# A change to a kernel

A Trainium2 kernel in raw Bass. Each change is traced through the code before it is run; then its result is given, and at the end why.

## The inputs

From the reference program:

~~~python
kernel_name = 'mk_decoder_preln_d2_seqx_r8_c6e62e'
~~~

The reference program's inputs, by name, type and shape:

~~~text
x: float32 [32, 128, 128]
ctx_1024: float32 [32, 128, 128]
L0_attn_w_q: float32 [128, 128]
L0_attn_w_k: float32 [128, 128]
L0_attn_w_v: float32 [128, 128]
L0_attn_w_o: float32 [128, 128]
L0_attn_rel_bias_table: float32 [32, 16]
L0_xattn_Wq: float32 [1024, 128]
L0_xattn_bq: float32 [1024]
L0_xattn_Wk: float32 [1024, 128]
L0_xattn_bk: float32 [1024]
L0_xattn_Wv: float32 [1024, 128]
L0_xattn_bv: float32 [1024]
L0_xattn_Wo: float32 [128, 1024]
L0_xattn_bo: float32 [128]
L0_ffn_Wg: float32 [128, 8]
L0_ffn_bg: float32 [8]
L0_ffn_W1: float32 [8, 128, 512]
L0_ffn_b1: float32 [8, 512]
L0_ffn_W2: float32 [8, 512, 128]
L0_ffn_b2: float32 [8, 128]
L0_ffn_gamma: float32 [128]
L0_ffn_beta: float32 [128]
L1_attn_w_q: float32 [1024, 128]
L1_attn_w_kv: float32 [128, 128]
L1_attn_w_out: float32 [128, 1024]
L1_attn_ln_g: float32 [128]
L1_attn_ln_b: float32 [128]
L1_attn_lno_g: float32 [128]
L1_attn_lno_b: float32 [128]
L1_xattn_Wq: float32 [128, 128]
L1_xattn_bq: float32 [128]
L1_xattn_Wk: float32 [128, 128]
L1_xattn_bk: float32 [128]
L1_xattn_Wv: float32 [128, 128]
L1_xattn_bv: float32 [128]
L1_xattn_Wo: float32 [128, 128]
L1_xattn_bo: float32 [128]
L1_ffn_expert_sel: float32 [64, 128]
L1_ffn_keys: float32 [64, 128, 128]
L1_ffn_values: float32 [64, 128, 128]
~~~

## The kernel

This version passes the check below. Parts that the changes do not touch are left out, as marked.

~~~python
from collections import namedtuple
from contextlib import ExitStack, contextmanager
import numpy as np
import concourse.bass as bass
from concourse import mybir
# ... lines 6 to 11 stand in the diff
ACT = mybir.ActivationFunctionType
AX_X = mybir.AxisListType.X
P = 128
NSEQ = 32
H = 16
DH = P // H
HG = 4
NG = H // HG
REP = 4
VW = 32
HID = 1024
HC = HID // P
EPS = 1e-5
# ... lines 25 to 28 left out
        self.sem = [nc.alloc_semaphore(f"{phase_name}_{name}_{s}") for s in range(slots)]
        self.per_turn, self.credit = per_turn, credit
    def at(self, turn, item=0):
        return turn * self.per_turn + (item + 1 + self.credit)
@contextmanager
def phase(nc):
    before = nc.snapshot_sems()
# ... lines 36 to 47 left out
def open_stages(eng, *opened):
    for stage in opened:
        for s in stage.sem:
            eng.sem_inc(s, stage.credit)
class Steps:
    def __init__(self, eng, sem, turn=0, per_turn=0):
        self.eng, self.sem, self.turn, self.per_turn, self.n, self.base = eng, sem, turn, per_turn, 0, 0
# ... lines 55 to 58 left out
    def after(self, n=None):
# ... lines 60 to 71 left out
    for engine, stage, length, follows in tasks:
# ... lines 73 to 75 left out
        at = first = max([0] + [end[f] for f in follows])
# ... lines 77 to 99 left out
def run(eng, order, turns, stages, steps=None, per_turn=0):
    def call(name, s, i, group):
        stages[name](s, i) if group is None else stages[name](s, i, group)
    for name, s, late, group in order:
        if not late:
            call(name, s, 0, group)
    with eng.Fori(1, turns) as i:
        if steps:
            steps.enter(i - 1, per_turn)
        for name, s, late, group in order:
            call(name, s, i - 1 if late else i, group)
    if steps:
        steps.leave(turns - 1)
    for name, s, late, group in order:
        if late:
            call(name, s, turns - 1, group)
def norm_stats(dve, steps, gate, x, stat, mom, done):
    steps.mark(dve.bn_stats(stat, x))
    steps.after()
    dve.sem_inc(gate, 1)
    steps.mark(dve.bn_aggr(mom, stat))
    steps.after()
    dve.tensor_scalar(mom[:, 1:2], mom[:, 1:2], EPS, None, ALU.add).then_inc(done, 1)
# ... lines 123 to 125 left out
def layer0_attention(nc, a, xres, scratch):
    SL = 4
    TURNS = NSEQ // SL
    PERIOD = 14.5
    LATENCY = 0.3
    with phase(nc) as ctx:
        def sb(name, shape, dt=F32):
            return ctx.enter_context(nc.sbuf_tensor(name, shape, dt))
        def sem(name):
            return nc.alloc_semaphore(name)
# ... lines 136 to 153 left out
        rstd = sb("rstd", [P, SL])
        xn, xt = sb("xn", [P, SL, P]), sb("xt", [P, SL, P])
# ... lines 156 to 158 left out
        nmx, eh = sb("nmx", [P, SL, H]), sb("eh", [P, SL, H * P])
        pt = sb("pt", [P, SL, H * P])
        rcp = sb("rcp", [P, SL, H])
        ao, aot = sb("ao", [P, SL, P]), sb("aot", [P, SL, P])
# ... lines 163 to 170 left out
        consts, consts_g, act_consts = sem("consts"), sem("consts_g"), sem("act_consts")
        vsteps, vgate, tgate = sem("vsteps"), sem("vgate"), sem("tgate")
        ctx_in = Stage(nc, "a0", "ctx_in", SL)
        t = stages(nc, "a0", SL, (
            "var", "rstd", "xn", "xt_ps", "xt", "v_ps", "v", "qk",
            "o_ps", "o", "ot_ps", "ao", "aot_ps", "aot", "x1_ps", "x1",
            "c_ps", "c", "g_ps", "g", "s_ps", "vo_ps", "e", "vo", "x2_ps", "colmax"), ("sh_ps", "nmx", "eh", "pt_ps", "pt"), ("qk_ps", "high"))
        def normed(n, before):
            return [("dve", ("norm", n), 0.75, before), ("pool", ("power", n), 0.5, [("dve", ("norm", n))]),
                    ("dve", ("centre", n), 0.3, [("pool", ("power", n))]),
                    ("pe", ("turn", n), 0.25, [("dve", ("centre", n))]),
                    ("act", ("turned", n), 0.2, [("pe", ("turn", n))])]
        order = timetable(
# ... lines 184 to 189 left out
            [task for g in range(NG) for task in (
                ("pe", ("scores", g), 0.7, [("dve", "split")] if g == 0 else [("act", "value")] if g == 1 else
                 [("act", ("exps", g - 2))]),
                ("dve", ("row_max", g), 0.65, [("pe", ("scores", g))]),
                ("act", ("exps", g), 1.1, [("dve", ("row_max", g))]))] +
            [task for g in range(NG) for task in (
                ("pe", ("turn_weights", g), 0.5,
                 [("act", ("exps", g)), ("act", ("exps", g + 2) if g < 2 else ("weights", g - 2))]),
                ("act", ("weights", g), 0.5, [("pe", ("turn_weights", g))]))] +
            [("pe", ("weigh", g), 0.45, [("act", ("weights", NG - 1))]) for g in range(NG)] +
            [("act", "heads", 0.5, [("pe", ("weigh", g)) for g in range(NG)]),
             ("pe", "turn_heads", 0.5, [("act", "heads")]),
             ("dve", "divide", 0.55, [("pe", "turn_heads")]),
             ("pe", "turn_out", 0.25, [("dve", "divide")]),
# ... lines 204 to 219 left out
        def _(sp):
# ... lines 221 to 239 left out
            open_stages(sp, ctx_in)
            with sp.Fori(0, TURNS) as i:
# ... lines 242 to 245 left out
        def _(pool):
            pool.memset(neghalf[:, :], -0.5).then_inc(consts_g, 1)
            pool.memset(ones[:, :], 1.0).then_inc(consts_g, 1)
            pool.memset(va[:, :, :, DH + 1:VW], 0.0).then_inc(consts_g, 1)
            pool.memset(va[:, :, :, DH:DH + 1], 1.0).then_inc(consts_g, 1)
            pool.wait_ge(consts_g, 4)
            open_stages(pool, t.rstd)
            def power(s, i, n):
                pool.wait_ge(t.var.sem[s], i * 2 + (n + 2))
                pool.tensor_tensor(rstd[:, s:s + 1], mom[:, s, 1:2], neghalf[:, :],
                                   ALU.pow).then_inc(t.rstd.sem[s], 1)
            run(pool, order["pool"], TURNS, {"power": power})
        @block.vector
        def _(dve):
            open_stages(dve, t.var, t.xn, t.qk, t.nmx, t.colmax, t.ao, t.vo, t.x1)
            dve.wait_ge(w_in, 16 * 18)
            dve.tensor_scalar(wq[:, :], wq[:, :], DH ** -0.5, None, ALU.mult).then_inc(consts, 1)
# ... lines 263 to 268 left out
            sc = 64 ** -0.5
            dve.wait_ge(fold_ps, 1)
            dve.wait_ge(consts_g, 4)
            dve.tensor_scalar(wqk[:, :], bank[1][0][:, 0:P], sc, None, ALU.mult).then_inc(fold_ready, 1)
            dve.tensor_scalar(ucol[:, :], bank[1][0][:, P:P + 1], sc, None, ALU.mult).then_inc(fold_ready, 1)
            dve.tensor_scalar(wr[:, :], ones[:, :], bank[1][0][:, P + 1:P + 2], sc, ALU.mult,
                              ALU.mult).then_inc(fold_ready, 1)
            dve.tensor_scalar(crow[:, :], ones[0:1, :], bank[1][1][0:1, P:P + 1], sc, ALU.mult,
                              ALU.mult).then_inc(fold_ready, 1)
# ... lines 278 to 281 left out
            def norm(s, i, n):
                if n:
                    dve.wait_ge(t.x1.sem[s], t.x1.at(i))
                dve.sem_inc(vgate, 1)
                steps.mark(dve.bn_stats(stat[:, s, :], xres[:, i * SL + s, :]))
                steps.after()
                dve.sem_inc(vgate, 1)
                steps.mark(dve.bn_aggr(mom[:, s, :], stat[:, s, :]))
                steps.after()
                dve.tensor_scalar(mom[:, s, 1:2], mom[:, s, 1:2], EPS, None,
                                  ALU.add).then_inc(t.var.sem[s], 1)
            def centre(s, i, n):
                dve.wait_ge(t.rstd.sem[s], i * 2 + (n + 2))
                dve.sem_inc(vgate, 1)
                dve.tensor_scalar(xn[:, s, :], xres[:, i * SL + s, :], mom[:, s, 0:1], rstd[:, s:s + 1],
                                  ALU.subtract, ALU.mult).then_inc(t.xn.sem[s], 1)
            def split(s, i):
                dve.wait_ge(t.high.sem[s], t.high.at(i, 0))
                dve.scalar_tensor_tensor(qs[:, s, :], qh[:, s, :], lowq[:, 0:1], bank[s][1][:, :],
                                         ALU.mult, ALU.add)
                dve.wait_ge(t.high.sem[s], t.high.at(i, 1))
                dve.scalar_tensor_tensor(ks[:, s, :], kh[:, s, :], lowk[:, 0:1], bank[s][0][:, :],
                                         ALU.mult, ALU.add).then_inc(t.qk.sem[s], 1)
            def row_max(s, i, g):
                dve.wait_ge(t.sh_ps.sem[s], t.sh_ps.at(i, g))
                dve.tensor_reduce(nmx[:, s, g * HG:(g + 1) * HG],
                                  bank[s][g % 2][:, :].rearrange("p (h k) -> p h k", h=HG),
                                  AX_X, ALU.max, negate=True).then_inc(t.nmx.sem[s], 1)
            def divide(s, i):
# ... lines 311 to 314 left out
                dve.tensor_tensor(ao[:, s, :].rearrange("p (h d) -> p h d", h=H), o[:, :, 0:DH],
                                  rcp[:, s, :].unsqueeze(2).to_broadcast([P, H, DH]),
                                  ALU.mult).then_inc(t.ao.sem[s], 1)
            def add1(s, i):
                dve.wait_ge(t.x1_ps.sem[s], t.x1_ps.at(i))
                dve.sem_inc(vgate, 1)
                dve.tensor_tensor(xres[:, i * SL + s, :], xres[:, i * SL + s, :], bank[s][1][:, 0:P],
                                  ALU.add).then_inc(t.x1.sem[s], 1)
            def col_max(s, i):
                dve.wait_ge(t.s_ps.sem[s], t.s_ps.at(i))
                dve.tensor_reduce(nmax[:, s:s + 1], bank[s][0][:, 0:P], AX_X, ALU.max,
                                  negate=True).then_inc(t.colmax.sem[s], 1)
            def scale_v(s, i):
# ... lines 328 to 331 left out
                dve.tensor_scalar(vo[:, s, :], bank[s][1][:, 0:P], einv[:, s:s + 1], None,
                                  ALU.mult).then_inc(t.vo.sem[s], 1)
            def add2(s, i):
                dve.wait_ge(t.x2_ps.sem[s], t.x2_ps.at(i))
                dve.sem_inc(vgate, 1)
                dve.tensor_tensor(xres[:, i * SL + s, :], xres[:, i * SL + s, :], bank[s][0][:, 0:P], ALU.add)
            run(dve, order["dve"], TURNS, {
                "norm": norm, "centre": centre, "split": split, "row_max": row_max,
                "divide": divide, "add1": add1, "col_max": col_max, "scale_v": scale_v, "add2": add2}, steps, SL * 6)
        @block.scalar
        def _(act):
            open_stages(act, t.xt, t.high, t.v, t.eh, t.pt, t.o, t.aot, t.c, t.g, t.e)
            act.wait_ge(consts_g, 4)
# ... lines 345 to 357 left out
            def exps(s, i, g):
                act.wait_ge(t.nmx.sem[s], t.nmx.at(i, g))
                for h in range(g * HG, (g + 1) * HG):
                    m = act.activation(eh[:, s, h * P:(h + 1) * P], bank[s][g % 2][:, h % HG * P:(h % HG + 1) * P],
                                       ACT.Exp, bias=nmx[:, s, h:h + 1])
# ... lines 363 to 383 left out
            run(act, order["act"], TURNS, {
                "turned": turned, "high": high, "value": value, "exps": exps, "weights": weights,
                "heads": heads, "out_turned": out_turned, "ctx_turned": ctx_turned, "keys": keys, "exp_cols": exp_cols})
        @block.tensor
        def _(pe):
            open_stages(pe, t.xt_ps, t.qk_ps, t.v_ps, t.sh_ps, t.pt_ps, t.o_ps, t.ot_ps, t.aot_ps,
# ... lines 390 to 409 left out
            pe.wait_ge(consts_g, 4)
            pe.wait_ge(bias_in, 32)
            def turn(s, i, n):
                pe.wait_ge(t.xn.sem[s], i * 2 + (n + 2))
                pe.transpose(bank[s][0][:, 0:P], xn[:, s, :], ident[:, :]).then_inc(t.xt_ps.sem[s], 1)
# ... lines 415 to 425 left out
            def scores(s, i, g):
                if g == 1:
                    pe.wait_ge(t.v.sem[s], t.v.at(i))
                    pe.sem_inc(tgate, 1)
                if g >= 2:
                    pe.wait_ge(t.eh.sem[s], t.eh.at(i, g - 2))
                    pe.sem_inc(tgate, 1)
# ... lines 433 to 465 left out
            def turn_out(s, i):
                pe.wait_ge(t.ao.sem[s], t.ao.at(i))
                pe.transpose(bank[s][0][:, 0:P], ao[:, s, :], ident[:, :]).then_inc(t.aot_ps.sem[s], 1)
# ... lines 469 to 499 left out
def normed_and_turned(nc, ctx, name, xres, xall, number_of_experts):
    TG = 4
    GROUPS = NSEQ // TG
    RING = 4
    PER_BANK = 512 // number_of_experts
    NL = -(-NSEQ // PER_BANK)
    def sb(n, shape, dt=F32):
        return ctx.enter_context(nc.sbuf_tensor(f"{name}_{n}", shape, dt))
    def sem(n):
        return nc.alloc_semaphore(f"{name}_{n}")
    ident, neghalf = sb("ident", [P, P]), sb("neghalf", [P, NSEQ])
    stat, mom, rstd = sb("stat", [P, NSEQ, 6]), sb("mom", [P, NSEQ, 2]), sb("rstd", [P, NSEQ])
    xn, xt = sb("xn", [P, NSEQ, P]), sb("xt", [P, NSEQ, P])
    turned = [ctx.enter_context(nc.psum_tensor(f"{name}_turned{b}", [P, 512], F32)) for b in range(RING)]
    logits = [ctx.enter_context(nc.psum_tensor(f"{name}_logits{b}", [P, 512], F32)) for b in range(NL)]
    w_in, pow_ready, stats_done, aggr_done, var_ready, rstd_ready, xn_ready = (
        sem("w_in"), sem("neghalf_ready"), sem("stats_done"), sem("aggr_done"), sem("var"), sem("rstd_ready"),
# ... lines 517 to 523 left out
    def pool_part(pool):
# ... lines 525 to 527 left out
        pool.tensor_tensor(rstd[:, :], mom[:, :, 1], neghalf[:, :], ALU.pow).then_inc(rstd_ready, 1)
    def dve_part(dve):
# ... lines 530 to 537 left out
        dve.tensor_scalar(mom[:, :, 1], mom[:, :, 1], EPS, None, ALU.add).then_inc(var_ready, 1)
# ... lines 539 to 576 left out
def layer0_routing(nc, a, xres, xall, acc, weight, xs):
    E, TG = 8, 4
    with phase(nc) as ctx:
        def sb(name, shape, dt=F32):
            return ctx.enter_context(nc.sbuf_tensor(f"r0_{name}", shape, dt))
        def sem(name):
            return nc.alloc_semaphore(f"r0_{name}")
# ... lines 584 to 587 left out
        logit, top, idx = sb("logit", [P, NSEQ, E]), sb("top", [P, NSEQ, 8]), sb("idx", [P, NSEQ, 8], U32)
# ... lines 589 to 613 left out
        def _(dve):
# ... lines 615 to 624 left out
            dve.tensor_tensor(gap[:, :], top[:, :, 1], top[:, :, 0], ALU.subtract).then_inc(gap_ready, 1)
# ... lines 626 to 645 left out
            dve.tensor_tensor(weight[:, :, :], weight[:, :, :], second[:, :, :], ALU.add).then_inc(weight_ready, 1)
            for g in range(n.groups):
                dve.wait_ge(bias_ps, g + 1)
                dve.tensor_tensor(n.rows(acc, g), n.rows(n.xn, g), by_bias[g % 2][:, :], ALU.add).then_inc(acc_ready, 1)
# ... lines 650 to 684 left out
def experts(nc, ctx_name, w1_dram, w2_dram, b1_dram, weight, xall, acc, n_experts, chunks, func):
    SL = 2
    TG = 4
    GROUPS = NSEQ // TG
    UP, DOWN = 4, 4
    TURNS = n_experts // SL
    N = SL * GROUPS
    RING, LEAD = (8, 3) if chunks == 1 else (2, 1)
    by_pool = [chunks == 1 and g % 4 != 3 for g in range(N)]
    SPLIT_AT = 2
    with phase(nc) as ctx:
        def sb(name, shape, dt=F32):
            return ctx.enter_context(nc.sbuf_tensor(f"{ctx_name}_{name}", shape, dt))
        def sem(name):
            return nc.alloc_semaphore(f"{ctx_name}_{name}")
# ... lines 700 to 712 left out
        w_high, w_split, pgate = sem("w_high"), sem("w_split"), sem("pgate")
# ... lines 714 to 731 left out
        def _(sp):
            sp.sem_inc(added, N)
            with sp.Fori(0, TURNS) as i:
# ... lines 735 to 743 left out
        def _(pool):
            pool.sem_inc(w_split, SL)
            def split_weights(i, s):
                pool.wait_ge(w_in[s], i * 32 + 32)
                pool.wait_ge(added, i * N + (s + 1) * GROUPS)
                pool.sem_inc(pgate, 1)
# ... lines 750 to 765 left out
        def _(pe):
            pe.sem_inc(up_ps, UP)
            pe.sem_inc(down_ps, RING)
# ... lines 769 to 801 left out
        def _(act):
            act.sem_inc(hidden_ready, UP)
            with act.Fori(0, TURNS) as i:
# ... lines 805 to 819 left out
        def _(dve):
            dve.sem_inc(mine_ready, 1)
            def add(i, n):
# ... lines 823 to 828 left out
                for k in range(TG):
                    q = g * TG + k
                    m = dve.scalar_tensor_tensor(acc[:, q, :], down[n % DOWN][:, k * P:(k + 1) * P],
                                                 mine[:, s, q:q + 1], acc[:, q, :], ALU.mult, ALU.add)
                m.then_inc(added, 1)
            def step(i, n, last):
# ... lines 835 to 837 left out
                add(i, n)
# ... lines 839 to 842 left out
def layer1_self_attention(nc, a, xres, acc):
    SL = 4
    TURNS = NSEQ // SL
# ... lines 846 to 849 left out
    with phase(nc) as ctx:
        def sb(name, shape, dt=F32):
            return ctx.enter_context(nc.sbuf_tensor(f"s1_{name}", shape, dt))
        def sem(name):
            return nc.alloc_semaphore(f"s1_{name}")
# ... lines 855 to 862 left out
        stat, mom, rstd = sb("stat", [P, SL, 6]), sb("mom", [P, SL, 2]), sb("rstd", [P, SL])
        y, xn, xt = sb("y", [P, SL, P]), sb("xn", [P, SL, P]), sb("xt", [P, SL, P])
        qt, kt, va = sb("qt", [P, SL, HC, P]), sb("kt", [P, SL, P]), sb("va", [P, SL, D + 1])
        nmx, ex = sb("nmx", [P, SL, H]), sb("ex", [P, SL, H * P])
        pt, rcp = sb("pt", [P, SL, H * P]), sb("rcp", [P, SL, H])
        ao, aot = sb("ao", [P, SL, HID]), sb("aot", [P, SL, HC, P])
        bank = [[ctx.enter_context(nc.psum_tensor(f"s1_bank{s}{b}", [P, 512], F32)) for b in range(2)]
                for s in range(SL)]
        w_in, consts_g, consts, vsteps, vgate, tgate = (
            sem("w_in"), sem("consts_g"), sem("consts"), sem("vsteps"), sem("vgate"), sem("tgate"))
        t = stages(nc, "s1", SL, (
            "var", "rstd", "xn", "xt_ps", "xt", "qa_ps", "qb_ps", "qa", "qb", "kv_ps", "kv",
            "aot_ps", "aota", "aotb", "out_ps", "ffn_added", "x_normed"), ("s_ps", "nmx", "e", "pt_ps", "pt", "o_ps", "ao"))
        NLOADS = 11
        def normed(n, before, use, length):
            return [("dve", ("norm", n), 0.75, before), ("pool", ("power", n), 0.5, [("dve", ("norm", n))]),
                    ("dve", (use, n), length, [("pool", ("power", n))])]
        order = timetable(
# ... lines 881 to 889 left out
            [task for g in range(NG) for task in (
                ("pe", ("scores", g), 1.1, ([("act", "keys_values")] + [("dve", "queries_b")] if g < 2 else
                                            [("act", ("exps", g - 2))])),
                ("dve", ("row_max", g), 0.65, [("pe", ("scores", g))]),
                ("act", ("exps", g), 1.1, [("dve", ("row_max", g))]))] +
            [task for g in range(NG) for task in (
                ("pe", ("turn_weights", g), 0.5,
                 [("act", ("exps", g)), ("act", ("exps", g + 2) if g < 2 else ("weights", g - 2))]),
                ("act", ("weights", g), 0.5, [("pe", ("turn_weights", g))]))] +
            [task for g in range(NG) for task in (
                ("pe", ("weigh", g), 0.9, [("act", ("weights", g + 2))] if g < 2 else [("dve", ("divide", g - 2))]),
                ("dve", ("divide", g), 0.65, [("pe", ("weigh", g))]))] +
            [("pe", "turn_out", 0.95, [("dve", ("divide", NG - 1))]),
# ... lines 903 to 908 left out
        def _(sp):
# ... lines 910 to 914 left out
            for n, src in enumerate((a.L0_ffn_gamma, a.L0_ffn_beta, a.L1_attn_lno_g, a.L1_attn_lno_b)):
                sp.dma_start(rows[:, n, :], src.rearrange("(a d) -> a d", a=1).to_broadcast([P, P])).then_inc(w_in, 16)
        @block.gpsimd
        def _(pool):
            pool.memset(neghalf[:, :], -0.5).then_inc(consts_g, 1)
            pool.memset(va[:, :, D:D + 1], 1.0).then_inc(consts_g, 1)
            pool.wait_ge(consts_g, 2)
            open_stages(pool, t.rstd)
            def power(s, i, n):
                pool.wait_ge(t.var.sem[s], i * NORMS + (n + 2))
                pool.tensor_tensor(rstd[:, s:s + 1], mom[:, s, 1:2], neghalf[:, :],
                                   ALU.pow).then_inc(t.rstd.sem[s], 1)
            run(pool, order["pool"], TURNS, {"power": power})
        @block.vector
        def _(dve):
            open_stages(dve, t.var, t.xn, t.qb, t.nmx, t.ao, t.aotb, t.ffn_added, t.x_normed)
            dve.wait_ge(w_in, 16 * (NLOADS + 1))
            dve.wait_ge(consts_g, 2)
            dve.tensor_copy(identb[:, :], ident[:, :]).then_inc(consts, 1)
            dve.tensor_copy(mask[:, :, :], mask_f[:, :].unsqueeze(1).to_broadcast([P, HG, P])).then_inc(consts, 1)
            dve.tensor_scalar(wq[:, :], wq[:, :], 1.0 / D, None, ALU.mult).then_inc(consts, 1)
            steps = Steps(dve, vsteps)
            def normed_rows(s, i, n):
                return (acc[:, i * SL + s, :], xres[:, i * SL + s, :], xn[:, s, :], bank[s][0][:, 0:P])[n]
            def norm(s, i, n):
# ... lines 940 to 945 left out
                dve.sem_inc(vgate, 1)
                norm_stats(dve, steps, vgate, normed_rows(s, i, n), stat[:, s, :], mom[:, s, :], t.var.sem[s])
            def centred(s, i, n, dst):
                dve.wait_ge(t.rstd.sem[s], i * NORMS + (n + 2))
                dve.sem_inc(vgate, 1)
                return dve.tensor_scalar(dst, normed_rows(s, i, n), mom[:, s, 0:1], rstd[:, s:s + 1],
                                         ALU.subtract, ALU.mult)
            def centre(s, i, n):
                done = t.x_normed if n == 1 else t.xn
                centred(s, i, n, xn[:, s, :]).then_inc(done.sem[s], 1)
            def gain_and_add(s, i, n):
# ... lines 957 to 959 left out
                steps.mark(dve.tensor_tensor(y[:, s, :], y[:, s, :], rows[:, gain, :], ALU.mult))
                steps.after()
                steps.mark(dve.tensor_tensor(y[:, s, :], y[:, s, :], rows[:, gain + 1, :], ALU.add))
                steps.after()
                dve.sem_inc(vgate, 1)
                added = dve.tensor_tensor(x, x, y[:, s, :], ALU.add)
# ... lines 966 to 971 left out
            def row_max(s, i, g):
                dve.wait_ge(t.s_ps.sem[s], t.s_ps.at(i, g))
                dve.tensor_reduce(nmx[:, s, g * HG:(g + 1) * HG],
                                  bank[s][g % 2][:, :].rearrange("p (h k) -> p h k", h=HG),
                                  AX_X, ALU.max, negate=True).then_inc(t.nmx.sem[s], 1)
            def divide(s, i, g):
# ... lines 978 to 981 left out
                dve.tensor_tensor(ao[:, s, g * HG * D:(g + 1) * HG * D].rearrange("p (h d) -> p h d", h=HG),
                                  o[:, :, 0:D], rcp[:, s, g * HG:(g + 1) * HG].unsqueeze(2).to_broadcast([P, HG, D]),
                                  ALU.mult).then_inc(t.ao.sem[s], 1)
# ... lines 985 to 988 left out
            run(dve, order["dve"], TURNS, {
                "norm": norm, "centre": centre, "gain_and_add": gain_and_add, "queries_b": queries_b,
                "row_max": row_max, "divide": divide, "out_b": out_b}, steps, SL * 18)
        @block.scalar
        def _(act):
            open_stages(act, t.xt, t.qa, t.kv, t.e, t.pt, t.aota)
# ... lines 995 to 1007 left out
            def exps(s, i, g):
                act.wait_ge(t.nmx.sem[s], t.nmx.at(i, g))
                for h in range(g * HG, (g + 1) * HG):
                    m = act.activation(ex[:, s, h * P:(h + 1) * P], bank[s][g % 2][:, h % HG * P:(h % HG + 1) * P],
                                       ACT.Exp, bias=nmx[:, s, h:h + 1])
# ... lines 1013 to 1020 left out
            run(act, order["act"], TURNS, {
                "turned": turned, "queries_a": queries_a, "keys_values": keys_values, "exps": exps,
                "weights": weights, "out_a": out_a})
        @block.tensor
        def _(pe):
            open_stages(pe, t.xt_ps, t.qa_ps, t.qb_ps, t.kv_ps, t.s_ps, t.pt_ps, t.o_ps, t.aot_ps,
# ... lines 1027 to 1029 left out
            pe.wait_ge(consts_g, 2)
            def turn(s, i):
                pe.wait_ge(t.xn.sem[s], t.xn.at(i))
                pe.transpose(bank[s][0][:, 0:P], xn[:, s, :], ident[:, :]).then_inc(t.xt_ps.sem[s], 1)
# ... lines 1034 to 1046 left out
            def scores(s, i, g):
# ... lines 1048 to 1052 left out
                pe.sem_inc(tgate, 1)
# ... lines 1054 to 1070 left out
            def weigh(s, i, g):
                if g < 2:
                    pe.wait_ge(t.pt.sem[s], t.pt.at(i, NG - 2 + g))
                else:
                    pe.wait_ge(t.ao.sem[s], t.ao.at(i, g - 2))
# ... lines 1076 to 1080 left out
            def turn_out(s, i):
                pe.wait_ge(t.ao.sem[s], t.ao.at(i, NG - 1))
                for c in range(HC):
                    m = pe.transpose(bank[s][c // 4][:, c % 4 * P:(c % 4 + 1) * P], ao[:, s, c * P:(c + 1) * P],
# ... lines 1085 to 1092 left out
            run(pe, order["pe"], TURNS, {
                "turn": turn, "queries": queries, "keys_values": keys_values, "scores": scores,
                "turn_weights": turn_weights, "weigh": weigh, "turn_out": turn_out,
                "project_out": project_out})
def layer1_cross_attention(nc, a, xres):
    SL = 4
    TURNS = NSEQ // SL
    PERIOD = 19.0
    LATENCY = 0.35
    KEEP = P // 10
    NBIAS = 2 * P
    COPIES = {"qh": (0, 1), "ql": (2, 3), "kh": (0, 2), "kl": (1, 3)}
    with phase(nc) as ctx:
        def sb(name, shape, dt=F32):
            return ctx.enter_context(nc.sbuf_tensor(f"c1_{name}", shape, dt))
        def sem(name):
            return nc.alloc_semaphore(f"c1_{name}")
# ... lines 1110 to 1113 left out
        left1, left2 = sb("left1", [1, NBIAS]), sb("left2", [1, NBIAS])
        bias = sb("bias", [3, NBIAS], BF16)
        onesb = sb("onesb", [3, P], BF16)
        ident, neghalf = sb("ident", [P, P]), sb("neghalf", [P, 1])
        stat, mom, rstd = sb("stat", [P, SL, 6]), sb("mom", [P, SL, 2]), sb("rstd", [P, SL])
        xn, xt = sb("xn", [P, SL, P]), sb("xt", [P, SL, P])
        cx, ct = sb("cx", [P, SL, P]), sb("ct", [P, SL, P])
        qh, kh = sb("qh", [P, SL, P], F16), sb("kh", [P, SL, P], F16)
        ql, kl = sb("ql", [P, SL, P], F16), sb("kl", [P, SL, P], F16)
        qs, ks = sb("qs", [P, SL, 4 * P], F16), sb("ks", [P, SL, 4 * P], F16)
        va, ot = sb("va", [P, SL, H, VW]), sb("ot", [P, SL, NG * P])
        sc = sb("sc", [P, SL, H * P])
        rest = sb("rest", [P, SL, HG, P])
# ... lines 1127 to 1133 stand in the diff
        picks = sem("picks")
        w_in, consts_g, parts_ready, bias_in, vsteps, vgate, tgate = (
            sem("w_in"), sem("consts_g"), sem("parts"), sem("bias_in"), sem("vsteps"), sem("vgate"), sem("tgate"))
        ctx_in = Stage(nc, "c1", "ctx_in", SL)
        t = stages(nc, "c1", SL, (
            "var", "rstd", "xn", "xt_ps", "xt", "c_ps", "c", "q_ps", "k_ps", "qs_ps", "ks_ps", "v_ps", "qh", "kh", "low", "v", "qk",
            "o_ps", "o", "ot_ps", "ao", "aot_ps", "aot", "x_ps"), ("s_ps", "s", "top8", "nmx", "rest", "next8", "over", "e", "kept", "pt_ps", "pt"))
        order = timetable(
            [("dve", "norm", 0.75, []),
             ("pool", "power", 0.50, [("dve", "norm")]),
             ("dve", "centre", 0.30, [("pool", "power")]),
             ("pe", "turn", 0.40, [("dve", "centre")]),
             ("act", "turned", 0.40, [("pe", "turn")]),
             ("pe", "project", 1.00, [("act", "turned")]),
             ("act", "high", 0.60, [("pe", "project")]),
             ("dve", "low", 0.70, [("act", "high")]),
             ("pe", "spread", 1.70, [("dve", "low")]),
             ("act", "spread", 1.20, [("pe", "spread")]),
             ("pe", "value", 0.40, [("act", "spread")]),
# ... lines 1153 to 1164 stand in the diff
                ("act", ("weights", g), 0.50, [("pe", ("turn_weights", g))]))] +
            [("pe", ("weigh", g), 0.45, [("act", ("weights", NG - 1))]) for g in range(NG)] +
            [("act", "heads", 0.6, [("pe", ("weigh", g)) for g in range(NG)]),
             ("pe", "turn_heads", 0.5, [("act", "heads")]),
             ("dve", "divide", 0.55, [("pe", "turn_heads")]),
             ("pe", "turn_out", 0.25, [("dve", "divide")]),
             ("act", "out_turned", 0.25, [("pe", "turn_out")]),
             ("pe", "project_out", 0.40, [("act", "out_turned")]),
             ("dve", "add", 0.25, [("pe", "project_out")])], PERIOD, LATENCY, SL)
        block = ctx.enter_context(nc.Block())
        @block.sync
        def _(sp):
            for dst, src in ((wv, a.c1_wv), (wo, a.c1_wo), (brow, a.c1_bias[:, 8 * P:10 * P]), (ident, a.ident)):
# ... lines 1178 to 1182 left out
                                 ).then_inc(w_in, 16)
            for dst, src in ((bq, a.L1_xattn_bq), (bk, a.L1_xattn_bk)):
                sp.dma_start(dst[:, :], src.rearrange("(p a) -> p a", a=1)).then_inc(w_in, 16)
            sp.wait_ge(parts_ready, 6)
            sp.dma_start(bias[:, :], parts[:, :, :]).then_inc(bias_in, 16)
            open_stages(sp, ctx_in)
            with sp.Fori(0, TURNS) as i:
                for s in range(SL):
                    sp.wait_ge(t.c_ps.sem[s], t.c_ps.at(i, -1))
                    sp.dma_start(cx[:, s, :], a.ctx_1024[i * SL + s]).then_inc(ctx_in.sem[s], 16)
        @block.gpsimd
        def _(pool):
            pool.memset(neghalf[:, :], -0.5).then_inc(consts_g, 1)
# ... lines 1196 to 1216 stand in the diff
            dve.tensor_scalar(wq[:, :], wq[:, :], DH ** -0.5, None, ALU.mult)
            dve.tensor_scalar(bq[:, :], bq[:, :], DH ** -0.5, None, ALU.mult).then_inc(parts_ready, 1)
            dve.wait_ge(parts_ready, 1)
            dve.wait_ge(picks, len(COPIES))
            for part, copies in COPIES.items():
                for copy in copies:
                    dve.tensor_copy(pick[part][:, :, :, copy, :],
                                    ident[:, :].rearrange("p (g j d) -> p j g d", g=NG, j=HG)).then_inc(picks, 1)
            dve.tensor_copy(parts[:, 0, :], brow[:, :]).then_inc(parts_ready, 1)
            dve.wait_ge(parts_ready, 2)
            dve.tensor_tensor(left1[:, :], brow[:, :], parts[:, 0, :], ALU.subtract).then_inc(parts_ready, 1)
            dve.wait_ge(parts_ready, 3)
            dve.tensor_copy(parts[:, 1, :], left1[:, :]).then_inc(parts_ready, 1)
# ... lines 1230 to 1234 left out
            def norm(s, i):
                dve.sem_inc(vgate, 1)
                norm_stats(dve, steps, vgate, xres[:, i * SL + s, :], stat[:, s, :], mom[:, s, :], t.var.sem[s])
            def centre(s, i):
                dve.wait_ge(t.rstd.sem[s], t.rstd.at(i))
                dve.sem_inc(vgate, 1)
                dve.tensor_scalar(xn[:, s, :], xres[:, i * SL + s, :], mom[:, s, 0:1], rstd[:, s:s + 1],
                                  ALU.subtract, ALU.mult).then_inc(t.xn.sem[s], 1)
            def low(s, i):
                dve.wait_ge(t.qh.sem[s], t.qh.at(i))
                dve.scalar_tensor_tensor(ql[:, s, :], bank[s][1][:, 0:P], bq[:, 0:1], qh[:, s, :], ALU.add, ALU.subtract)
                dve.wait_ge(t.kh.sem[s], t.kh.at(i))
                dve.scalar_tensor_tensor(kl[:, s, :], bank[s][0][:, 0:P], bk[:, 0:1], kh[:, s, :], ALU.add, ALU.subtract
                                         ).then_inc(t.low.sem[s], 1)
            def top8(s, i, g):
                dve.wait_ge(t.s.sem[s], t.s.at(i, g))
                dve.sem_inc(vgate, 1)
                for h in range(g * HG, (g + 1) * HG):
                    m = dve.max(top[:, s, h, :], sc[:, s, h * P:(h + 1) * P])
# ... lines 1254 to 1261 stand in the diff
            def next8(s, i, g):
                dve.wait_ge(t.rest.sem[s], t.rest.at(i, g))
                dve.sem_inc(vgate, 1)
# ... lines 1265 to 1276 stand in the diff
                steps.mark(dve.reciprocal(rcp[:, s, :], o[:, :, DH]))
                steps.after()
                dve.tensor_tensor(ao[:, s, :].rearrange("p (h d) -> p h d", h=H), o[:, :, 0:DH],
                                  rcp[:, s, :].unsqueeze(2).to_broadcast([P, H, DH]),
                                  ALU.mult).then_inc(t.ao.sem[s], 1)
            def add(s, i):
                dve.wait_ge(t.x_ps.sem[s], t.x_ps.at(i))
                dve.sem_inc(vgate, 1)
# ... lines 1285 to 1291 stand in the diff
            act.wait_ge(consts_g, 4)
            act.wait_ge(w_in, 16 * 14)
            act.wait_ge(parts_ready, 1)
            def turned(s, i):
                act.wait_ge(t.c_ps.sem[s], t.c_ps.at(i))
                act.copy(ct[:, s, :], bank[s][1][:, 0:P]).then_inc(t.c.sem[s], 1)
                act.wait_ge(t.xt_ps.sem[s], t.xt_ps.at(i))
                act.copy(xt[:, s, :], bank[s][0][:, 0:P]).then_inc(t.xt.sem[s], 1)
            def high(s, i):
                act.wait_ge(t.q_ps.sem[s], t.q_ps.at(i))
                act.activation(qh[:, s, :], bank[s][1][:, 0:P], ACT.Identity, bias=bq[:, 0:1]).then_inc(t.qh.sem[s], 1)
                act.wait_ge(t.k_ps.sem[s], t.k_ps.at(i))
                act.activation(kh[:, s, :], bank[s][0][:, 0:P], ACT.Identity, bias=bk[:, 0:1]).then_inc(t.kh.sem[s], 1)
# ... lines 1305 to 1313 left out
            def scores(s, i, g):
                act.wait_ge(t.s_ps.sem[s], t.s_ps.at(i, g))
                act.copy(sc[:, s, g * 512:(g + 1) * 512], bank[s][g % 2][:, :]).then_inc(t.s.sem[s], 1)
            def exps(s, i, g):
                act.wait_ge(t.kept.sem[s], t.kept.at(i, g - 1))
                act.wait_ge(t.nmx.sem[s], t.nmx.at(i, g))
                for h in range(g * HG, (g + 1) * HG):
                    m = act.activation(ex[:, s, h % HG * P:(h % HG + 1) * P], sc[:, s, h * P:(h + 1) * P],
                                       ACT.Exp, bias=nmx[:, s, h:h + 1])
# ... lines 1323 to 1332 left out
            run(act, order["act"], TURNS, {
                "turned": turned, "high": high, "spread": spread, "value": value, "scores": scores, "exps": exps,
                "weights": weights, "heads": heads, "out_turned": out_turned})
        @block.tensor
        def _(pe):
            open_stages(pe, t.xt_ps, t.c_ps, t.q_ps, t.k_ps, t.qs_ps, t.ks_ps, t.v_ps, t.s_ps, t.pt_ps, t.o_ps, t.ot_ps, t.aot_ps, t.x_ps)
            pe.wait_ge(w_in, 16 * 14)
            pe.wait_ge(parts_ready, 6)
            pe.wait_ge(picks, 3 * len(COPIES))
            pe.wait_ge(bias_in, 16)
            pe.wait_ge(consts_g, 4)
            def add_row(out, first):
                pe.matmul(out, onesb[:, :], bias[:, first:first + P], start=True, stop=False)
            def turn(s, i):
                pe.wait_ge(t.xn.sem[s], t.xn.at(i))
                pe.wait_ge(ctx_in.sem[s], i * 16 + 17)
                pe.transpose(bank[s][1][:, 0:P], cx[:, s, :], ident[:, :]).then_inc(t.c_ps.sem[s], 1)
                pe.transpose(bank[s][0][:, 0:P], xn[:, s, :], ident[:, :]).then_inc(t.xt_ps.sem[s], 1)
# ... lines 1351 to 1355 left out
            def spread(s, i):
                pe.wait_ge(t.low.sem[s], t.low.at(i))
# ... lines 1358 to 1364 left out
            def value(s, i):
                pe.wait_ge(t.qk.sem[s], t.qk.at(i))
                pe.sem_inc(tgate, 1)
# ... lines 1368 to 1370 left out
            def scores(s, i, g):
# ... lines 1372 to 1377 left out
                pe.sem_inc(tgate, 1)
# ... lines 1379 to 1383 left out
            def turn_weights(s, i, g):
# ... lines 1385 to 1388 left out
                pe.wait_ge(t.kept.sem[s], t.kept.at(i, g))
                for j in range(HG):
                    h = g * HG + j
                    m = pe.transpose(bank[s][g % 2][:, j * P:(j + 1) * P], sc[:, s, h * P:(h + 1) * P], ident[:, :])
# ... lines 1393 to 1407 left out
            def turn_out(s, i):
                pe.wait_ge(t.ao.sem[s], t.ao.at(i))
                pe.transpose(bank[s][0][:, 0:P], ao[:, s, :], ident[:, :]).then_inc(t.aot_ps.sem[s], 1)
            def project_out(s, i):
                pe.wait_ge(t.aot.sem[s], t.aot.at(i))
                pe.sem_inc(tgate, 1)
# ... lines 1414 to 1416 left out
            run(pe, order["pe"], TURNS, {
                "turn": turn, "project": project, "spread": spread, "value": value, "scores": scores, "turn_weights": turn_weights,
                "weigh": weigh, "turn_heads": turn_heads, "turn_out": turn_out, "project_out": project_out})
def layer1_experts(nc, a, xres, xs, ys, out):
    E, KEPT, TG, SB = 64, 4, 4, 8
    BANKS = NSEQ // SB
    TILES = NSEQ * KEPT + E
    GROUPS = TILES // TG
    RING = 6
    TURNS = GROUPS // RING
# ... lines 1427 to 1429 left out
    with phase(nc) as ctx:
        def sb(name, shape, dt=F32):
            return ctx.enter_context(nc.sbuf_tensor(f"e1_{name}", shape, dt))
        def sem(name):
            return nc.alloc_semaphore(f"e1_{name}")
# ... lines 1435 to 1438 left out
        stat, mom, rstd = sb("stat", [P, NSEQ, 6]), sb("mom", [P, NSEQ, 2]), sb("rstd", [P, NSEQ])
        xn, xt = sb("xn", [P, NSEQ, P]), sb("xt", [P, 2, TG * P])
        sel, rest, top = sb("sel", [P, NSEQ, E]), sb("rest", [P, SB, E]), sb("top", [P, NSEQ, 8])
# ... lines 1442 to 1447 left out
        place, kept = sb("place", [P, NSEQ, E]), sb("kept", [P, NSEQ, 8])
# ... lines 1449 to 1459 left out
        w_in, consts_g, consts = sem("w_in"), sem("consts_g"), sem("consts")
        unit_in = [sem(f"unit_in{r}") for r in range(WR)]
        unit_high, unit_low = sem("unit_high"), sem("unit_low")
        vsteps, var_ready, rstd_ready, xn_ready = sem("vsteps"), sem("var"), sem("rstd"), sem("xn")
# ... lines 1464 to 1478 left out
        def flow(eng, first, second, third):
# ... lines 1480 to 1492 left out
            with eng.Fori(0, TURNS - 1) as i:
                turn(i, False)
            turn(TURNS - 1, True)
        @block.sync
        def _(sp):
# ... lines 1498 to 1505 left out
            for r in range(RING):
                sp.sem_inc(y_out[r], 16)
# ... lines 1508 to 1523 left out
            with sp.Fori(0, TURNS - 1) as i:
                turn(i, False)
            turn(TURNS - 1, True)
# ... lines 1527 to 1532 left out
        def _(pool):
            pool.memset(neghalf[:, :], -0.5).then_inc(consts_g, 1)
            pool.memset(ones[:, :], 1.0).then_inc(consts_g, 1)
            pool.wait_ge(consts_g, 2)
            def power(b):
                pool.wait_ge(var_ready, b + 1)
                pool.tensor_tensor(rstd[:, b * SB:(b + 1) * SB], mom[:, b * SB:(b + 1) * SB, 1],
                                   neghalf[:, 0:SB], ALU.pow).then_inc(rstd_ready, 1)
            def low(u):
# ... lines 1542 to 1545 left out
            power(0)
            power(1)
            for u in range(0, 3):
                low(u)
            power(2)
            for u in range(3, 8):
                low(u)
            power(3)
            for u in range(8, UNITS):
                low(u)
            for b in range(BANKS):
                pool.wait_ge(address_ready, b + 1)
                for q in range(b * SB, (b + 1) * SB):
                    for k in range(KEPT):
                        pool.indirect_dma_start(xs, bass.IndirectOffsetOnAxis(ap=address[:, q, k:k + 1], axis=0),
                                                xn[:, q, :], None).then_inc(scattered, 16)
            for r in range(RING):
                pool.wait_ge(y_out[r], 16 * (TURNS + 1))
# ... lines 1564 to 1571 left out
        def _(dve):
            steps = Steps(dve, vsteps)
            def stats(b):
# ... lines 1575 to 1582 left out
                dve.tensor_scalar(mom[:, b * SB:(b + 1) * SB, 1], mom[:, b * SB:(b + 1) * SB, 1], EPS, None,
                                  ALU.add).then_inc(var_ready, 1)
            def centre(b):
                dve.wait_ge(rstd_ready, b + 1)
                for q in range(b * SB, (b + 1) * SB):
                    m = dve.tensor_scalar(xn[:, q, :], xres[:, q, :], mom[:, q, 0:1], rstd[:, q:q + 1],
                                          ALU.subtract, ALU.mult)
                m.then_inc(xn_ready, 1)
            def choose(b):
                seqs = range(b * SB, (b + 1) * SB)
                dve.wait_ge(sel_ready, b + 1)
                for q in seqs:
                    m = dve.max(top[:, q, :], sel[:, q, :])
                steps.mark(m)
                steps.after()
                steps.mark(dve.tensor_scalar(top[:, b * SB:(b + 1) * SB, KEPT:8], top[:, b * SB:(b + 1) * SB, KEPT:8],
                                             0.0, -1.0, ALU.mult, ALU.add))
                steps.after()
                for q in seqs:
                    m = dve.match_replace(rest[:, q % SB, :], top[:, q, :], sel[:, q, :], -1.0)
                steps.mark(m)
                steps.after()
                dve.tensor_scalar(mine[:, b * SB:(b + 1) * SB, :], rest[:, :, :], 0.0, None,
                                  ALU.is_lt).then_inc(mine_ready, 1)
                dve.wait_ge(mine_ready, b + 1)
                steps.mark(dve.tensor_reduce(in_bank[:, :], mine[:, b * SB:(b + 1) * SB, :].rearrange("p s e -> p e s"),
                                             AX_X, ALU.add))
                steps.after()
                dve.tensor_tensor(earlier[:, b + 1, :], earlier[:, b, :], in_bank[:, :], ALU.add
# ... lines 1612 to 1615 left out
            dve.tensor_scalar(edges[:, :], number[:, 0:NSEQ], float(P), None, ALU.mult).then_inc(consts, 1)
            for k in range(TILES // E):
                dve.tensor_scalar(tile_no[:, k * E:(k + 1) * E], number[0:E, :], float(k * E), None,
                                  ALU.add).then_inc(consts, 1)
            dve.memset(earlier[:, 0, :], 0.0).then_inc(earlier_ready, 1)
            dve.wait_ge(consts, 2 + TILES // E)
            dve.tensor_tensor(upto_me[:, :], before_me[:, :], ident[:, :], ALU.add).then_inc(consts, 1)
# ... lines 1623 to 1636 left out
            dve.wait_ge(consts_g, 2)
# ... lines 1638 to 1641 left out
            steps.mark(dve.tensor_reduce(tiles[:, :], filled[:, :], AX_X, ALU.add))
            steps.after()
            dve.tensor_scalar(slots_row[:, :], ones[0:E, :], tiles[:, 0:1], float(P), ALU.mult,
                              ALU.mult).then_inc(tiles_ready, 1)
            dve.tensor_scalar(tiles_row[:, :], ones[0:E, :], tiles[:, 0:1], None, ALU.mult).then_inc(tiles_ready, 1)
            def addresses(b):
                part = slice(b * SB, (b + 1) * SB)
                dve.wait_ge(place_ps, b + 1)
                steps.mark(dve.scalar_tensor_tensor(
                    place[:, part, :].rearrange("p s e -> p (s e)"), logits[b][:, :], 1.0,
                    mine[:, part, :].rearrange("p s e -> p (s e)"), ALU.add, ALU.mult))
                steps.after()
                for q in range(b * SB, (b + 1) * SB):
                    m = dve.max(kept[:, q, :], place[:, q, :])
                steps.mark(m)
                steps.after()
                steps.mark(dve.tensor_scalar(slot[:, :, :], kept[:, part, 0:KEPT], -1.0, None, ALU.add))
# ... lines 1659 to 1674 left out
            dve.tensor_scalar(past[:, :], tile_no[:, :], last_tile[:, 0:1], None, ALU.is_ge).then_inc(past_ready, 1)
# ... lines 1676 to 1678 left out
            dve.tensor_scalar(whose[:, :], counts[0:1, 64:64 + TILES], float(E - 1), float(4 * P), ALU.min,
                              ALU.mult).then_inc(whose_ready, 1)
            for b in range(BANKS):
                part = slice(b * SB, (b + 1) * SB)
                for k in range(KEPT):
                    steps.mark(dve.tensor_tensor(same[:, :, :], place[:, part, :],
                                                 kept[:, part, k:k + 1].to_broadcast([P, SB, E]), ALU.is_equal))
                    steps.after()
                    steps.mark(dve.tensor_tensor(same[:, :, :], same[:, :, :], sel[:, part, :], ALU.mult))
# ... lines 1688 to 1690 left out
            dve.sem_inc(xl_ready, 2)
            dve.sem_inc(hl_ready, 2)
            dve.sem_inc(y_ready[0], 2)
# ... lines 1694 to 1710 left out
            dve.sem_inc(combined, CR)
# ... lines 1712 to 1723 left out
        def _(act):
# ... lines 1725 to 1744 left out
            act.sem_inc(xh_ready, 2)
            act.sem_inc(hh_ready, 2)
            act.sem_inc(y_ready[1], 2)
# ... lines 1748 to 1763 left out
        def _(pe):
            pe.sem_inc(rows_ps, RING)
            pe.sem_inc(up_ps, XR)
            pe.sem_inc(down_ps, XR)
# ... lines 1768 to 1792 left out
            for b in range(BANKS):
# ... lines 1794 to 1797 left out
                if b == 1:
                    pe.wait_ge(consts, 6)
                    pe.wait_ge(consts_g, 2)
# ... lines 1801 to 1936 left out
~~~

## The check

Each version is built for the chip and then run in the instruction-level simulator with its race detector on. The run must end, and the outputs must be finite and agree with the reference within bounds. A version can fail by a data race, a semaphore race, a deadlock, NaN or inf, wrong values, a read of memory that it has not written, or a refusal by the build. The simulator fills memory that was never written with NaN and refuses most reads of bytes that still belong to an earlier tile.

## Change 1, to the kernel above

~~~diff
--- before.py
+++ after.py
@@ -6,6 +6,7 @@
 F32 = mybir.dt.float32
 F16 = mybir.dt.float16
 BF16 = mybir.dt.bfloat16
+U8 = mybir.dt.uint8
 U32 = mybir.dt.uint32
 I32 = mybir.dt.int32
 ALU = mybir.AluOpType
@@ -1127,7 +1128,7 @@
         top, next_ = sb("top", [P, SL, H, 8]), sb("next", [P, SL, H, 8])
         nmx = sb("nmx", [P, SL, H])
         ex, pt = sb("ex", [P, SL, HG * P]), sb("pt", [P, SL, H * P])
-        over = sb("over", [P, SL, HG, P], BF16)
+        over, minus = sb("over", [P, SL, HG, P], BF16), sb("minus", [P, 1])
         rcp, ao, aot = sb("rcp", [P, SL, H]), sb("ao", [P, SL, P]), sb("aot", [P, SL, P])
         bank = [[ctx.enter_context(nc.psum_tensor(f"c1_bank{s}{b}", [P, 512], F32)) for b in range(2)]
                 for s in range(SL)]
@@ -1153,12 +1154,13 @@
              ("act", "value", 0.20, [("pe", "value")])] +
             score_tasks("scores", 0.5, "act", "scores", 0.5, [("act", "spread")], [("act", "value")]) +
             [task for g in range(NG) for task in (
-                ("dve", ("top8", g), 0.85, [("act", ("scores", g))]),
-                ("dve", ("rest", g), 0.95, [("dve", ("top8", g))] + ([("dve", ("next8", g - 1))] if g else [])),
-                ("act", ("exps", g), 1.15, [("dve", ("rest", g))] + ([("pool", ("keep", g - 1))] if g else [])),
-                ("dve", ("next8", g), 0.85, [("dve", ("rest", g))]),
-                ("dve", ("above", g), 0.75, [("dve", ("next8", g))] + ([("pool", ("keep", g - 1))] if g else [])),
-                ("pool", ("keep", g), 1.25, [("dve", ("above", g)), ("act", ("exps", g))]))] +
+                ("dve", ("top8", g), 1.10, [("act", ("scores", g))]),
+                ("pool", ("negate", g), 0.30, [("dve", ("top8", g))]),
+                ("dve", ("rest", g), 1.40, [("dve", ("top8", g))] + ([("dve", ("next8", g - 1))] if g else [])),
+                ("act", ("exps", g), 1.55, [("pool", ("negate", g))] + ([("pool", ("keep", g - 1))] if g else [])),
+                ("dve", ("next8", g), 1.10, [("dve", ("rest", g))]),
+                ("pool", ("above", g), 1.20, [("dve", ("next8", g))] + ([("pool", ("keep", g - 1))] if g else [])),
+                ("pool", ("keep", g), 1.20, [("pool", ("above", g)), ("act", ("exps", g))]))] +
             [task for g in range(NG) for task in (
                 ("pe", ("turn_weights", g), 0.85,
                  [("pool", ("keep", g)), ("act", ("scores", NG - 1))] + ([("act", ("weights", g - 2))] if g > 1 else [])),
@@ -1196,21 +1198,31 @@
             pool.memset(va[:, :, :, DH + 1:VW], 0.0).then_inc(consts_g, 1)
             pool.memset(va[:, :, :, DH:DH + 1], 1.0).then_inc(consts_g, 1)
             pool.memset(onesb[:, :], 1.0).then_inc(consts_g, 1)
-            pool.wait_ge(consts_g, 4)
-            open_stages(pool, t.rstd)
+            pool.memset(minus[:, :], -1.0).then_inc(consts_g, 1)
+            pool.wait_ge(consts_g, 5)
+            open_stages(pool, t.rstd, t.nmx, t.over, t.kept)
             def power(s, i):
                 pool.wait_ge(t.var.sem[s], t.var.at(i))
                 pool.tensor_tensor(rstd[:, s:s + 1], mom[:, s, 1:2], neghalf[:, :],
                                    ALU.pow).then_inc(t.rstd.sem[s], 1)
+            def negate(s, i, g):
+                pool.wait_ge(t.top8.sem[s], t.top8.at(i, g))
+                pool.tensor_tensor(nmx[:, s, g * HG:(g + 1) * HG], top[:, s, g * HG:(g + 1) * HG, 0],
+                                   minus[:, :].to_broadcast([P, HG]), ALU.mult).then_inc(t.nmx.sem[s], 1)
+            def above(s, i, g):
+                pool.wait_ge(t.next8.sem[s], t.next8.at(i, g))
+                pool.tensor_tensor(over[:, s, :, :], sc[:, s, g * 512:(g + 1) * 512].rearrange("p (h k) -> p h k", h=HG),
+                                   next_[:, s, g * HG:(g + 1) * HG, KEEP - 9:KEEP - 8].to_broadcast([P, HG, P]),
+                                   ALU.is_ge).then_inc(t.over.sem[s], 1)
             def keep(s, i, g):
                 pool.wait_ge(t.over.sem[s], t.over.at(i, g))
                 pool.wait_ge(t.e.sem[s], t.e.at(i, g))
                 pool.tensor_tensor(sc[:, s, g * 512:(g + 1) * 512].rearrange("p (h k) -> p h k", h=HG), over[:, s, :, :],
                                    ex[:, s, :].rearrange("p (h k) -> p h k", h=HG), ALU.mult).then_inc(t.kept.sem[s], 1)
-            run(pool, order["pool"], TURNS, {"power": power, "keep": keep})
+            run(pool, order["pool"], TURNS, {"power": power, "negate": negate, "above": above, "keep": keep})
         @block.vector
         def _(dve):
-            open_stages(dve, t.var, t.xn, t.low, t.top8, t.nmx, t.rest, t.next8, t.over, t.kept, t.ao)
+            open_stages(dve, t.var, t.xn, t.low, t.top8, t.rest, t.next8, t.ao)
             dve.wait_ge(w_in, 16 * 14)
             for part in COPIES:
                 dve.memset(pick[part][:, :, :, :, :], 0.0).then_inc(picks, 1)
@@ -1254,8 +1266,7 @@
                 m.then_inc(t.top8.sem[s], 1)
             def rest_of_scores(s, i, g):
                 dve.wait_ge(t.top8.sem[s], t.top8.at(i, g))
-                dve.tensor_scalar(nmx[:, s, g * HG:(g + 1) * HG], top[:, s, g * HG:(g + 1) * HG, 0], -1.0, None,
-                                  ALU.mult).then_inc(t.nmx.sem[s], 1)
+                dve.wait_ge(t.next8.sem[s], t.next8.at(i, g - 1))
                 for h in range(g * HG, (g + 1) * HG):
                     m = dve.match_replace(rest[:, s, h % HG, :], top[:, s, h, :], sc[:, s, h * P:(h + 1) * P], -3.0e38)
                 m.then_inc(t.rest.sem[s], 1)
@@ -1265,12 +1276,6 @@
                 for h in range(g * HG, (g + 1) * HG):
                     m = dve.max(next_[:, s, h, :], rest[:, s, h % HG, :])
                 m.then_inc(t.next8.sem[s], 1)
-            def above(s, i, g):
-                dve.wait_ge(t.next8.sem[s], t.next8.at(i, g))
-                dve.wait_ge(t.kept.sem[s], t.kept.at(i, g - 1))
-                dve.tensor_tensor(over[:, s, :, :], sc[:, s, g * 512:(g + 1) * 512].rearrange("p (h k) -> p h k", h=HG),
-                                  next_[:, s, g * HG:(g + 1) * HG, KEEP - 9:KEEP - 8].to_broadcast([P, HG, P]),
-                                  ALU.is_ge).then_inc(t.over.sem[s], 1)
             def divide(s, i):
                 dve.wait_ge(t.ot_ps.sem[s], t.ot_ps.at(i))
                 o = bank[s][0][:, :].rearrange("p (h d) -> p h d", h=H)
@@ -1285,7 +1290,7 @@
                 dve.tensor_tensor(xres[:, i * SL + s, :], xres[:, i * SL + s, :], bank[s][1][:, 0:P], ALU.add)
             run(dve, order["dve"], TURNS, {
                 "norm": norm, "centre": centre, "low": low, "top8": top8, "rest": rest_of_scores,
-                "next8": next8, "above": above, "divide": divide, "add": add}, steps, SL * 3)
+                "next8": next8, "divide": divide, "add": add}, steps, SL * 3)
         @block.scalar
         def _(act):
             open_stages(act, t.xt, t.c, t.qh, t.kh, t.qk, t.v, t.s, t.e, t.pt, t.o, t.aot)
~~~

### Trace

1. Hunks, in order.
 - `U8` alias added; no printed line uses it.
 - `minus` [P,1] F32 added in SBUF; `over` unchanged.
 - Timetable: `negate` (pool) is new, `above` moves from dve to pool, `exps` follows `negate`, and lengths change.
 - Pool: a fifth memset on `consts_g`, its own wait raised to 5, and `t.nmx`, `t.over`, `t.kept` opened there. `negate` and `above` are defined and added to the dictionary.
 - DVE: those three stages are no longer opened.
 - `rest_of_scores` loses the `nmx` write and gains a wait on `t.next8.at(i, g - 1)`.
 - DVE `above` is removed with its waits on `next8` and `kept.at(i, g - 1)`, and its dictionary entry goes.

2. Stage numbers. `at` gives turn * per_turn + item + 1 + credit. The literal `i * 2 + (n + 2)`, used on stages that are not grouped, fits a credit of 1 there. With four items per turn and a credit of 2 for the grouped stages, `kept.at(0, -1)` = 2, `kept.at(0, 0)` = 3, `kept.at(3, 1)` = 16 and `kept.at(7, 3)` = 34. Each moved stage must be opened exactly once. The new lists are pool: rstd, nmx, over, kept; dve: var, xn, low, top8, rest, next8, ao. `nmx`, `over` and `kept` appear once each, now on the engine that increments them. Counts match.

3. `consts_g`. Can ACT and PE, which still wait for 4, pass too early now that five increments exist? All five come from Pool memsets in issue order, and `minus` is the last. ScalarE/VectorE/GpSimdE queues are strict FIFO by the Trainium skill's PSUM page. Value 4 therefore stands for `neghalf`, both `va` parts and `onesb`, the four that ACT and PE wait for. Only Pool reads `minus`, after `pool.wait_ge(consts_g, 5)`. That wait also matters because Pool itself reads `minus` after writing it. Closed.

4. Operands of `negate`. `top[:, s, g*4:(g+1)*4, 0]` is [128,4] with step 8. `minus[:, :].to_broadcast([P, HG])` is [128,4], and so is the output. All are F32 in SBUF, so the ban on Pool touching PSUM is not met. The value is the same -top as before.

5. Operands of `above`. `sc` viewed as [128,4,128], `next_` at index 12-9 = 3 broadcast to [128,4,128], and `over` BF16 are all SBUF. The expression is the one DVE ran. Pool already mixes BF16 and F32 in `keep`. Is `is_ge` accepted on Pool? The Trainium skill does not list ALU operations per engine; nothing printed forbids it. 0 and 1 are exact in BF16.

6. `nmx`, write after read. `negate(s,i,g)` overwrites what `exps(s,i-1,g)` read. Pool ran `keep(s,i-1,g)` before it, and that one waited `t.e.at(i-1, g)`. ACT therefore had finished. Read after write: `act.wait_ge(t.nmx.sem[s], t.nmx.at(i, g))`. For i=0, g=0 the value is 3, two credits plus one `negate`. Closed.

7. `top`, now read by Pool. Could `top8(i+1,g)` overwrite it under `negate(i,g)`? `top8(i+1,g)` waits for ACT's `s` of turn i+1. ACT issues that after `exps(i,g)`, which waited for `nmx.at(i, g)`. Closed, given that the timetable keeps one slot's turns apart.

8. `next_`, now read by Pool while DVE writes it. DVE once had its own order here. The new chain is: `above(i,g)` raises `over`; `keep(i,g)` waits for it and raises `kept`; PE `turn_weights(i,g)` waits `kept.at(i, g)`; PE then reaches the next turn's scores for the slot; ACT copies them into `s`; `top8`, `rest` and `next8` follow. For g=3 the same chain holds through `turn_weights(i,3)`. The write of turn i+1 is behind the read of turn i.

9. `sc`. `keep(g)` overwrites group g. Its readers are `top8` and `rest` on DVE, `above` on Pool and `exps` on ACT. `keep` waits `over.at(i, g)`; `above` had waited for `next8(g)`, which followed `rest(g)`; and `keep` waits `e.at(i, g)` directly. All four readers are covered.

10. `rest`. `rest_of_scores(g)` overwrites what `next8(g-1)` reads. Removing the `nmx` instruction and DVE's `above` takes away an intervening operation and a wait. The new `dve.wait_ge(t.next8.sem[s], t.next8.at(i, g - 1))` replaces them. At i=0, g=0 it needs 2, the credit DVE opened; at i=1, g=0 it needs 6, reached by `next8(0,3)`. At i=7, g=3 it needs 33, after `next8(7,2)`. The task list names `next8(g-1)` for g>0, so no self-wait precedes its increment.

11. `over`, the weakest place. `above(g)` overwrites `over[:, s]`, which `keep(g-1)` reads, and the `kept.at(i, g - 1)` wait is gone. Both are now on Pool, and the task list puts `("pool", ("keep", g - 1))` before `above(g)`. Can core k write before it has read? The GPSIMD page says a core starts instruction N+1 as soon as it finishes its share of N, and each core keeps to its own 16 partitions. The stale-read warning there concerns partitions a different core wrote. Both instructions have the same partition split, so each core reads before it writes. No semaphore covers the pair, so this rests on same-engine order; the Trainium skill does not say how the detector treats it. The read of `over` in `keep`, a read after write, keeps its own wait.

12. `ex`. `exps(g)` still waits `kept.at(i, g - 1)` before overwriting what `keep(g-1)` read. With `kept` opened on Pool, exps(0,0) needs 2 and gets it after the constants. No cycle arises: the Pool opening depends on nothing from ACT.

13. Deadlock. The edges are scores, top8, negate, exps, keep, and top8, rest, next8, above, keep, plus keep(g-1) into exps(g) and above(g), and next8(g-1) into rest(g). Every wait has a matching task edge, and all point forward. DVE load per period is 0.75+0.30+0.70+4*3.60+0.55+0.25 = 16.95, below 19. Pool is 0.50+4*2.70 = 11.30, ACT 13.45. The placement code is left out, so fragmentation cannot be checked; the load totals do not exceed the period.

14. Space growth is one [P,1] F32 tensor, which is small.

15. Weighing. Counts, values, first reads and cross-engine overwrites close. The riskiest new access is the write of `over` by Pool's `above(g)` after `keep(g-1)`; it rests on the task edge `[("pool", ("keep", g - 1))]` and Pool's in-order work on the same partitions. If anything fails, a reported race there comes first, then a refusal of `is_ge` on Pool. The forecast is a pass.

Verdict before the run: it passes the check (chance of passing: 69 in 100).

### Result

The version was refused by the build.

~~~text
AssertionError: tensor_tensor on nc.gpsimd: is_ge with in0 dt.float32, in1 dt.float32 and out dt.bfloat16 has no Pool-engine datapath: with a floating-point out the Pool engine runs only pow, or add, subtract and mult on floating-point inputs (neuron-cc: NCC_IBIR766 "the Pool engine only supports pow/add/subtract/mult for float TensorTensor", or NCC_IXCG966 / NCC_IXCG083 when in0 is a 32- or 64-bit integer); use nc.vector.tensor_tensor
  line 1222, in _: run(pool, order["pool"], TURNS, {"power": power, "negate": negate, "above": above, "keep": keep})
  line 106, in run: call(name, s, 0, group)
  line 103, in call: stages[name](s, i) if group is None else stages[name](s, i, group)
  line 1214, in above: pool.tensor_tensor(over[:, s, :, :], sc[:, s, g * 512:(g + 1) * 512].rearrange("p (h k) -> p h k", h=HG),
~~~

## Trying a fix

The build refuses `pool.tensor_tensor(over[:, s, :, :], ...)` in `above`: `ALU.is_ge` has float32 inputs and a bfloat16 output. For a floating-point output a Pool `tensor_tensor`, as the message puts it, runs only pow, or add, subtract and mult on floating-point inputs. Change 1 moved this comparison from `dve` to `pool`; step 5 left that question open. `negate` and `keep` use mult on floats and fit the rule. An engine that compares is needed, so `above` alone returns to `dve`, with its `kept.at(i, g - 1)` wait, its opening of `t.over` and its task edges. A `U8` output would hand `keep` an integer factor with a floating-point output. At the changed lengths DVE would hold 16.95 + 4 * 0.75 = 19.95, above PERIOD 19.0, so its three lengths return also, giving 16.15.

~~~diff
--- before.py
+++ after.py
@@ -1155,11 +1155,11 @@
             score_tasks("scores", 0.5, "act", "scores", 0.5, [("act", "spread")], [("act", "value")]) +
             [task for g in range(NG) for task in (
-                ("dve", ("top8", g), 1.10, [("act", ("scores", g))]),
+                ("dve", ("top8", g), 0.85, [("act", ("scores", g))]),
                 ("pool", ("negate", g), 0.30, [("dve", ("top8", g))]),
-                ("dve", ("rest", g), 1.40, [("dve", ("top8", g))] + ([("dve", ("next8", g - 1))] if g else [])),
+                ("dve", ("rest", g), 0.95, [("dve", ("top8", g))] + ([("dve", ("next8", g - 1))] if g else [])),
                 ("act", ("exps", g), 1.55, [("pool", ("negate", g))] + ([("pool", ("keep", g - 1))] if g else [])),
-                ("dve", ("next8", g), 1.10, [("dve", ("rest", g))]),
-                ("pool", ("above", g), 1.20, [("dve", ("next8", g))] + ([("pool", ("keep", g - 1))] if g else [])),
-                ("pool", ("keep", g), 1.20, [("pool", ("above", g)), ("act", ("exps", g))]))] +
+                ("dve", ("next8", g), 0.85, [("dve", ("rest", g))]),
+                ("dve", ("above", g), 0.75, [("dve", ("next8", g))] + ([("pool", ("keep", g - 1))] if g else [])),
+                ("pool", ("keep", g), 1.20, [("dve", ("above", g)), ("act", ("exps", g))]))] +
             [task for g in range(NG) for task in (
                 ("pe", ("turn_weights", g), 0.85,
@@ -1201,5 +1201,5 @@
             pool.memset(minus[:, :], -1.0).then_inc(consts_g, 1)
             pool.wait_ge(consts_g, 5)
-            open_stages(pool, t.rstd, t.nmx, t.over, t.kept)
+            open_stages(pool, t.rstd, t.nmx, t.kept)
             def power(s, i):
                 pool.wait_ge(t.var.sem[s], t.var.at(i))
@@ -1210,9 +1210,4 @@
                 pool.tensor_tensor(nmx[:, s, g * HG:(g + 1) * HG], top[:, s, g * HG:(g + 1) * HG, 0],
                                    minus[:, :].to_broadcast([P, HG]), ALU.mult).then_inc(t.nmx.sem[s], 1)
-            def above(s, i, g):
-                pool.wait_ge(t.next8.sem[s], t.next8.at(i, g))
-                pool.tensor_tensor(over[:, s, :, :], sc[:, s, g * 512:(g + 1) * 512].rearrange("p (h k) -> p h k", h=HG),
-                                   next_[:, s, g * HG:(g + 1) * HG, KEEP - 9:KEEP - 8].to_broadcast([P, HG, P]),
-                                   ALU.is_ge).then_inc(t.over.sem[s], 1)
             def keep(s, i, g):
                 pool.wait_ge(t.over.sem[s], t.over.at(i, g))
@@ -1220,8 +1215,8 @@
                 pool.tensor_tensor(sc[:, s, g * 512:(g + 1) * 512].rearrange("p (h k) -> p h k", h=HG), over[:, s, :, :],
                                    ex[:, s, :].rearrange("p (h k) -> p h k", h=HG), ALU.mult).then_inc(t.kept.sem[s], 1)
-            run(pool, order["pool"], TURNS, {"power": power, "negate": negate, "above": above, "keep": keep})
+            run(pool, order["pool"], TURNS, {"power": power, "negate": negate, "keep": keep})
         @block.vector
         def _(dve):
-            open_stages(dve, t.var, t.xn, t.low, t.top8, t.rest, t.next8, t.ao)
+            open_stages(dve, t.var, t.xn, t.low, t.top8, t.rest, t.next8, t.over, t.ao)
             dve.wait_ge(w_in, 16 * 14)
             for part in COPIES:
@@ -1277,4 +1272,10 @@
                     m = dve.max(next_[:, s, h, :], rest[:, s, h % HG, :])
                 m.then_inc(t.next8.sem[s], 1)
+            def above(s, i, g):
+                dve.wait_ge(t.next8.sem[s], t.next8.at(i, g))
+                dve.wait_ge(t.kept.sem[s], t.kept.at(i, g - 1))
+                dve.tensor_tensor(over[:, s, :, :], sc[:, s, g * 512:(g + 1) * 512].rearrange("p (h k) -> p h k", h=HG),
+                                  next_[:, s, g * HG:(g + 1) * HG, KEEP - 9:KEEP - 8].to_broadcast([P, HG, P]),
+                                  ALU.is_ge).then_inc(t.over.sem[s], 1)
             def divide(s, i):
                 dve.wait_ge(t.ot_ps.sem[s], t.ot_ps.at(i))
@@ -1291,5 +1292,5 @@
             run(dve, order["dve"], TURNS, {
                 "norm": norm, "centre": centre, "low": low, "top8": top8, "rest": rest_of_scores,
-                "next8": next8, "divide": divide, "add": add}, steps, SL * 3)
+                "next8": next8, "above": above, "divide": divide, "add": add}, steps, SL * 3)
         @block.scalar
         def _(act):
~~~

The comparison stands where the passing version had it, and Pool keeps only pow and float mult. `over` and `kept` are each opened once; `above(0)` gets `kept` 2 from Pool's opening. `negate` stays on Pool, ordered by `top8` and `nmx`. New risks are the left-out placement code with a changed task mix, and a semaphore race on `consts_g`, where ACT and PE wait for 4 of 5. Both look small, since the loads fit and the memsets are in order. Chance of passing: 84 in 100.

The patched version passed the check.

The run confirms the cause and the patch, which cures the fault; it was not run on a chip. The comparison leaves Pool, so that half of the move is given up, while `negate` stays. "An engine that compares is needed" goes too far: the message speaks of `tensor_tensor` alone. "Pool keeps only pow and float mult" omits its memsets. The `U8` alternative, the restored lengths and the `consts_g` waits were not tested alone.

## Why change 1 failed

The deciding rule comes from the message: it judges a Pool `tensor_tensor` by its operation together with its dtypes. The refusal comes while instructions are being emitted, so no schedule or semaphore value matters. Before the change these lines were protected by their engine, since the comparison was a `dve.tensor_tensor`; the message itself points back to that form.

On a chip. The build refuses this version, so no program exists and nothing reaches a chip.

The trace in hindsight. Step 5 went wrong. It reached the deciding question, "Is `is_ge` accepted on Pool?", and closed it with "nothing printed forbids it", so a missing rule was taken as permission. "The expression is the one DVE ran" shows only that DVE accepts it. The warning sign was in the code: the Pool `tensor_tensor` lines printed before the change use `ALU.pow` or `ALU.mult`, and `is_ge` is the one comparison that the change moves there. Step 15 kept the refusal only as a second possibility, behind a race.

Step 11 named a possible race report on `over` and rested on same-engine order. In the patched version the two instructions are on different engines again, and `above` waits for `kept.at(i, g - 1)`. Whether the detector would object to the Pool pair without that wait was not run.

The counts in steps 2, 6, 10 and 13 recompute correctly: 16 and 34 for `kept`, 3 for `nmx`, 33 for `next8`, and loads of 16.95, 11.30 and 13.45. Step 13's "Every wait has a matching task edge" is too wide: at g = 0 the waits for `kept.at(i, g - 1)` and `next8.at(i, g - 1)` have no edge in the task list, and are met by the opening credit or by the previous turn's last group.

To carry over. When a change moves a `tensor_tensor` from VectorE to Pool, check its ALU operation together with the input and output dtypes against what Pool runs. With a floating-point out, the message allows only `pow`, or `add`, `subtract` and `mult` on floating-point inputs.
